# A change to a kernel

A Trainium2 kernel in raw Bass. Each change is traced through the code before it is run; then its result is given, and at the end why.

## The inputs

The reference program's inputs, by name, type and shape:

~~~text
x: float32 [64, 128, 256]
adj: float32 [64, 128, 128]
nodemask: float32 [64, 128]
L0_gnn_Wqk: float32 [256, 512]
L0_gnn_Wv: float32 [256, 256]
L1_gnn_W1: float32 [512, 256]
L1_gnn_b1: float32 [512]
L1_gnn_gamma: float32 [512]
L1_gnn_beta: float32 [512]
L1_gnn_W2: float32 [256, 512]
L1_gnn_b2: float32 [256]
~~~

## The kernel

This version passes the check below. Parts that the changes do not touch are left out, as marked.

~~~python
from contextlib import ExitStack
import concourse.bass as bass
from concourse import mybir
ALU = mybir.AluOpType
ACT = mybir.ActivationFunctionType
F32 = mybir.dt.float32
F32R = mybir.dt.float32r
BF16 = mybir.dt.bfloat16
AX_X = mybir.AxisListType.X
P = 128
EPS = 1e-5
class Group:
    def __init__(self, it, k):
        self.n = it * 2 + k
        self.half = it + k // 2
        self.par = k % 2
def wait(eng, sem, value):
    if isinstance(value, int) and value <= 0:
        return
    eng.wait_ge(sem, value)
def plain(eng, sem):
    eng.wait_ge(sem, 1)
def build_program(nc, x, adj, nodemask, Wqk, Wv, W1, b1, gamma, beta, W2, b2, out):
    B, N, D = x.shape
    DH = W1.shape[0]
    GR = 4
    NG = B // GR
    DC = D // P
    HC = DH // P
    GN = GR * N
    W2N = D + 2
    ALL = (0, 1, 2, 3)
    HALVES = ((0, 1), (2, 3))
    assert N == P and DC == 2 and HC == 4 and GN == 512 and NG % 2 == 0
    with ExitStack() as ctx:
        def sb(name, shape, dt=F32):
            return ctx.enter_context(nc.sbuf_tensor(name, shape, dt))
        def sem(name):
            return ctx.enter_context(nc.semaphore(name))
# ... lines 40 to 124 left out
        ps = ctx.enter_context(nc.psum_tensor("ps", [P, 8, 512], F32))
# ... lines 126 to 134 left out
        LAST_BANK = (0, 1, 2, 3)
        ps_c2 = ps[:, 6:8, :].rearrange("p a (b d) -> p (a b) d", d=D)
        s = {name: sem(name) for name in """
            wqk_loaded wv_loaded w1_loaded vec_loaded w2_loaded b2_loaded ident_zero ident_ready ones_ready consts_ready wqk_tr wqk_copied m_done vec_tr w1_tr w2_tr
            m_hi_ready m_lo_ready wv_hi_ready wv_lo_ready w1_hi_ready w1_lo_ready w2_hi_ready w2_lo_ready
            vec_ready beta_ready w2t_ready w2g_ready w2mean_done w2beta_done w2c_ready cbeta_ready
            xt_done ht_done t_done s_done pt_done v_done wt_done pcol_done g_done z_done w1_done w2_done qt_done c2_done
            xt_ready xt_hi_ready xt_lo_ready tt_ready am_ready w_ready wrow_ready wmax_ready wbias_ready e_ready
            einv_ready prow_ready pcol_ready
            hn_ready ht_ready cnt_ready cnt1_ready be_ready he_ready deg_ready deg1_ready dinv_ready dn_ready pn_ready
            rr_ready gp_ready gp_hi_ready gp_lo_ready r1_ready st1_ready mv1_ready ve1_ready rstd1_ready x1_ready
            zt_hi_ready zt_lo_ready h_ready h_hi_ready h_lo0_ready h_lo_ready sq_ready q1_ready q_ready ssq_ready
            hmu2_ready hvar_ready hve_ready rs_ready u0_ready u_ready u_hi_ready u_lo_ready
            base0_ready base_ready f_ready st2_ready mv2_ready ve2_ready rstd2_ready nmr_ready y_ready y2_ready
# ... lines 149 to 153 left out
        M_LOADS = 3
        block = ctx.enter_context(nc.Block())
        @block.sync
        def _(sp):
            def load(g):
                rows = bass.ds(g.n * GR, GR)
                sp.dma_start(x_in[:, g.par], x[rows].rearrange("b n d -> n b d")).then_inc(x_loaded[g.par], 16)
                sp.dma_start(a_in[:, g.par], adj[rows].rearrange("b n e -> n b e")).then_inc(a_loaded[g.par], 16)
                sp.dma_start(edge_in[:, g.par], adj[rows, 0, :].partition_broadcast(P)).then_inc(m_loaded[g.par], 16)
                sp.dma_start(mask_in[:, g.par], nodemask[rows].partition_broadcast(P)).then_inc(m_loaded[g.par], 16)
                sp.dma_start(mrow_in[:, g.par], nodemask[rows]).then_inc(m_loaded[g.par], 16)
            def load_over(old, new):
                wait(sp, s["mv1_ready"], old.n + 1)
                wait(sp, s["am_ready"], old.n + 1)
                load(new)
            def store(g):
                plain(sp, a_loaded[0])
                sp.wait_ge(s["y_ready"], g.n * GR + GR)
                sp.dma_start(out[bass.ds(g.n * GR, GR)].rearrange("b n d -> n b d"), y[:, g.par]).then_inc(
                    stored[g.par], 16)
            def store_last(g):
                for ks, written in zip(HALVES, (s["y_ready"], s["y2_ready"])):
                    sp.wait_ge(written, (g.n * GR if ks[0] == 0 else 0) + len(ks))
                    sp.dma_start(out[g.n * GR + ks[0]:g.n * GR + ks[-1] + 1].rearrange("b n d -> n b d"),
                                 y[:, g.par, ks[0]:ks[-1] + 1]).then_inc(stored[g.par], 16)
# ... lines 179 to 203 left out
        def _(pe):
            def split_product(o, w, m, first, last):
                for j, (a, b) in enumerate(((1, 0), (0, 1), (0, 0))):
                    mm = nc.tensor.matmul(o, w[a], m[b], start=first and j == 0, stop=last and j == 2)
                return mm
            def warm_up():
                pe.wait_ge(s["ident_ready"], 1)
                for i in range(12):
                    nc.tensor.transpose(ps[:, 7, (i % 4) * P:(i % 4 + 1) * P], ident[:], ident[:])
            def wqk_transposes():
                pe.wait_ge(s["wqk_loaded"], 16)
                for part in range(2):
                    for a in range(DC):
                        for c in range(DC):
                            mm = nc.tensor.transpose(ps[:, 4 + part, a * D + c * P:a * D + (c + 1) * P],
                                                     wqk_raw[:, c, part * D + a * P:part * D + (a + 1) * P], ident[:])
                    mm.then_inc(s["wqk_tr"], 1)
            def m_product():
                pe.wait_ge(s["wqk_copied"], 2)
                for c in range(DC):
                    for a in range(DC):
                        mm = nc.tensor.matmul(ps[:, 6, c * D:(c + 1) * D], wq_t[:, a, c * P:(c + 1) * P],
                                              wk_t[:, a, :], start=a == 0, stop=a == DC - 1)
                mm.then_inc(s["m_done"], 1)
            def w1_transposes():
                pe.wait_ge(s["w1_loaded"], 16)
                for c in range(DC):
                    for hc in range(HC):
                        mm = nc.tensor.transpose(ps[:, 4 + c, hc * P:(hc + 1) * P],
                                                 w1_raw[:, hc, c * P:(c + 1) * P], ident[:])
                mm.then_inc(s["w1_tr"], 1)
                pe.wait_ge(s["vec_loaded"], 16 * 3)
                nc.tensor.transpose(ps[:, 7, 0:3 * HC], vec_rows[:], ident[0:3 * HC, 0:3 * HC]).then_inc(
                    s["vec_tr"], 1)
            def w2_transposes():
                pe.wait_ge(s["w2_loaded"], 16)
                pe.wait_ge(s["vec_ready"], 1)
                for hc in range(HC):
                    for c in range(DC):
                        off = (hc % 2) * D + c * P
                        mm = nc.tensor.transpose(ps[:, 6 + hc // 2, off:off + P],
                                                 w2_raw[:, c, hc * P:(hc + 1) * P], ident[:])
                mm.then_inc(s["w2_tr"], 1)
            def w2_mean():
                pe.wait_ge(s["w1_lo_ready"], 1)
                pe.wait_ge(s["w2g_ready"], 1)
                for hc in range(HC):
                    mm = nc.tensor.matmul(ps[:, 4, 0:D], ones_mean[:], w2_g[:, hc, :], start=hc == 0,
                                          stop=hc == HC - 1)
                mm.then_inc(s["w2mean_done"], 1)
            def w2_beta():
                pe.wait_ge(s["w2t_ready"], 1)
                pe.wait_ge(s["beta_ready"], 1)
                for hc in range(HC):
                    mm = nc.tensor.matmul(ps[:, 5, 0:D], beta_rows[:, hc, :], w2_t[:, hc, :],
                                          start=hc == 0, stop=hc == HC - 1)
                mm.then_inc(s["w2beta_done"], 1)
            def transpose_inputs(m):
                pe.wait_ge(x_loaded[m.par], 16 * (m.half + 1))
                wait(pe, s["r1_ready"], m.n * GR)
                for c in range(DC):
                    for k in range(GR):
                        mm = nc.tensor.transpose(ps_xt[:, c, k * N:(k + 1) * N],
                                                 x_in[:, m.par, k, c * P:(c + 1) * P], ident[:])
                    mm.then_inc(s["xt_done"], 1)
            def transpose_incidence(m):
                pe.wait_ge(s["hn_ready"], m.n + 1)
                wait(pe, s["rr_ready"], m.n)
                wait(pe, s["ssq_ready"], m.n - 1)
                for k in range(GR):
                    mm = nc.tensor.transpose(ps_ht[:, k, :], hn[:, k, :], ident_bf[:])
                mm.then_inc(s["ht_done"], 1)
            def t_product(n):
                pe.wait_ge(s["xt_ready"], n.n * DC + DC)
                for c in range(DC):
                    pe.wait_ge(s["xt_lo_ready"], n.n * DC + c + 1)
                    for co in range(DC):
                        mm = split_product(ps_xt[:, co, :],
                                           (m_hi[:, c, co * P:(co + 1) * P], m_lo[:, c, co * P:(co + 1) * P]),
                                           (xt_hi[:, c, :], xt_lo[:, c, :]), c == 0, c == DC - 1)
                mm.then_inc(s["t_done"], 1)
            def s_product(n):
                pe.wait_ge(s["tt_ready"], n.n + 1)
                pe.wait_ge(s["xt_ready"], n.n * DC + DC)
                wait(pe, s["u0_ready"], n.n * GR - GR)
                for k in range(GR):
                    for c in range(DC):
                        mm = nc.tensor.matmul(ps_s[:, k, :], tt[:, c, k * N:(k + 1) * N], xt[:, c, k * N:(k + 1) * N],
                                              start=c == 0, stop=c == DC - 1)
                mm.then_inc(s["s_done"], 1)
            def p_transposes(n):
                pe.wait_ge(s["pn_ready"], n.n + 1)
                pe.wait_ge(s["ht_ready"], n.n + 1)
                for k in range(GR):
                    mm = nc.tensor.transpose(ps_pt[:, k, :], pn[:, k, :], ident[:])
                mm.then_inc(s["pt_done"], 1)
            def v_product(n, ks):
                for k in ks:
                    for c in range(DC):
                        mm = split_product(ps_v[:, k, :], (xt_hi[:, c, k * N:(k + 1) * N],
                                                           xt_lo[:, c, k * N:(k + 1) * N]),
                                           (wv_hi[:, c, :], wv_lo[:, c, :]), c == 0, c == DC - 1)
                    mm.then_inc(s["v_done"], 1)
            def w_transpose(n):
                pe.wait_ge(s["w_ready"], n.n * GR + GR)
                nc.tensor.transpose(ps[0:GR, 2, 0:N], w_col[:], ident[:]).then_inc(s["wt_done"], 1)
            def p_transpose(n):
                plain(pe, s["ident_ready"])
                pe.wait_ge(s["prow_ready"], n.n + 1)
                nc.tensor.transpose(ps[:, 2, N:N + GR], p_row[:], ident[0:GR, 0:GR]).then_inc(s["pcol_done"], 1)
            def g_product(n):
                pe.wait_ge(s["rr_ready"], n.n + 1)
                pe.wait_ge(s["pcol_ready"], n.n + 1)
                for k in range(GR):
                    mm = nc.tensor.matmul(ps_s[:, k, :], ht[:, k, :], rr[:, k, :], start=True, stop=True)
                mm.then_inc(s["g_done"], 1)
            def z_product(g):
                pe.wait_ge(s["gp_ready"], g.n + 1)
                wait(pe, s["u0_ready"], g.n * GR - 1)
                for k in range(GR):
                    pe.wait_ge(s["x1_ready"], g.n * GR + k + 1)
                    for c in range(DC):
                        mm = nc.tensor.matmul(ps_zt[:, c, k * N:(k + 1) * N], x1[:, g.par, k, c * P:(c + 1) * P],
                                              gp[:, g.par, k, :], start=True, stop=True)
                mm.then_inc(s["z_done"], 1)
            def w1_product(g):
                for hc in range(HC):
                    if hc == 2:
                        wait(pe, s["f_ready"], g.n * GR - GR)
                    for c in range(DC):
                        if hc == 0:
                            pe.wait_ge(s["zt_lo_ready"], g.n * DC + c + 1)
                        mm = split_product(ps[:, W1_BANK[hc], :],
                                           (w1_hi[:, c, hc * P:(hc + 1) * P], w1_lo[:, c, hc * P:(hc + 1) * P]),
                                           (zt_hi[:, c, :], zt_lo[:, c, :]), c == 0, c == DC - 1)
                    mm.then_inc(s["w1_done"], 1)
            def w2_product(g, n, k):
                if k == 2:
                    pe.wait_ge(s["u0_ready"], g.n * GR + 1)
                if k == 3:
                    pe.wait_ge(s["gp_ready"], n.n + 1)
                for hc in range(HC):
                    if k == 0:
                        pe.wait_ge(s["h_lo_ready" if hc else "h_lo0_ready"], g.n * (HC - 1) + hc if hc else g.n + 1)
                    if k == 0 and hc == HC - 1:
                        pe.wait_ge(s["h_ready"], g.n * HC + HC)
                    mm = split_product(ps[:, W2_BANK[k], 0:W2N],
                                       (h_hi[:, hc, k * N:(k + 1) * N], h_lo[:, hc, k * N:(k + 1) * N]),
                                       (w2_hi[:, hc, :], w2_lo[:, hc, :]), hc == 0, hc == HC - 1)
                mm.then_inc(s["w2_done"], 1)
            def q_transposes(g):
                pe.wait_ge(s["q_ready"], g.n + 1)
                pe.wait_ge(s["rr_ready"], g.n + 2)
                for k in range(GR):
                    mm = nc.tensor.transpose(ps_qt[:, k, :], q[:, k * N:(k + 1) * N], ident[:])
                mm.then_inc(s["qt_done"], 1)
            def q_last(g):
                pe.wait_ge(s["q_ready"], g.n + 1)
                for k in range(GR):
                    mm = nc.tensor.transpose(ps[:, 4, k * N:(k + 1) * N], q[:, k * N:(k + 1) * N], ident[:])
                mm.then_inc(s["qt_done"], 1)
            def w2_last(g):
                for hc in range(HC):
                    pe.wait_ge(s["h_lo_ready" if hc else "h_lo0_ready"], g.n * (HC - 1) + hc if hc else g.n + 1)
                    if hc == 0:
                        pe.wait_ge(s["r1_ready"], g.n * GR + GR)
                        pe.wait_ge(s["gp_ready"], g.n + 1)
                        pe.wait_ge(s["ssq_ready"], g.n)
                        pe.wait_ge(s["u0_ready"], g.n * GR)
                    for k in range(GR):
                        mm = split_product(ps[:, LAST_BANK[k], 0:W2N],
                                           (h_hi[:, hc, k * N:(k + 1) * N], h_lo[:, hc, k * N:(k + 1) * N]),
                                           (w2_hi[:, hc, :], w2_lo[:, hc, :]), hc == 0, hc == HC - 1)
                        if hc == HC - 1:
                            mm.then_inc(s["w2_done"], 1)
            def c2_product(g, h_group):
                pe.wait_ge(s["h_ready"], h_group.n * HC + HC)
                pe.wait_ge(s["gp_lo_ready"], g.n + 1)
                pe.wait_ge(s["u_lo_ready"], g.n + 1)
                for k in range(GR):
                    mm = split_product(ps_c2[:, k, :], (gp_hi[:, g.par, k, :], gp_lo[:, g.par, k, :]),
                                       (u_hi[:, k, :], u_lo[:, k, :]), True, True)
                mm.then_inc(s["c2_done"], GR)
            def c2_last(g, ks):
                for k in ks:
                    pe.wait_ge(s["u_ready"], g.n * GR + k + 1)
                    if k == 0:
                        pe.wait_ge(s["f_ready"], g.n * GR)
                    mm = nc.tensor.matmul(ps_c2[:, k, :], gp[:, g.par, k, :], u[:, k, :], start=True, stop=True)
                mm.then_inc(s["c2_done"], len(ks))
            def step(g, n, m, last):
                z_product(g)
                t_product(n)
                transpose_incidence(n)
                w1_product(g)
                s_product(n)
                p_transposes(n)
                v_product(n, (0, 1))
                w_transpose(n)
                v_product(n, (2, 3))
                if last:
                    c2_product(last, g)
                else:
                    pe.wait_ge(s["w2_lo_ready"], 1)
                p_transpose(n)
                w2_product(g, n, 0)
                g_product(n)
                w2_product(g, n, 1)
                w2_product(g, n, 2)
                if m:
                    transpose_inputs(m)
                q_transposes(g)
                w2_product(g, n, 3)
            first = Group(0, 0)
            warm_up()
            transpose_inputs(first)
            wqk_transposes()
            pe.wait_ge(s["ones_ready"], 1)
            transpose_incidence(first)
            m_product()
            w1_transposes()
            pe.wait_ge(s["m_lo_ready"], 1)
            t_product(first)
            w2_transposes()
            s_product(first)
            p_transposes(first)
            pe.wait_ge(s["wv_lo_ready"], 1)
            v_product(first, (0,))
            w_transpose(first)
            v_product(first, (1, 2, 3))
            p_transpose(first)
            g_product(first)
            w2_mean()
            transpose_inputs(Group(0, 1))
            w2_beta()
            pe.wait_ge(s["cbeta_ready"], 1)
            pe.wait_ge(s["w2c_ready"], 1)
            step(Group(0, 0), Group(0, 1), Group(0, 2), None)
            step(Group(0, 1), Group(0, 2), Group(0, 3), Group(0, 0))
            with pe.Fori(1, NG // 2 - 1) as it:
                for k in range(2):
                    step(Group(it, k), Group(it, k + 1), Group(it, k + 2), Group(it - 1, k + 1))
            step(Group(0, NG - 2), Group(0, NG - 1), None, Group(0, NG - 3))
            end = Group(0, NG - 1)
            z_product(end)
            w1_product(end)
            c2_product(Group(0, NG - 2), end)
            w2_last(end)
            q_last(end)
            for ks in HALVES:
                c2_last(end, ks)
        @block.scalar
        def _(act):
            def zt_high(g):
                act.wait_ge(s["z_done"], g.n + 1)
                for c in range(DC):
                    nc.scalar.copy(zt_hi[:, c, :], ps_zt[:, c, :]).then_inc(s["zt_hi_ready"], 1)
            def t_copy(n):
                act.wait_ge(s["t_done"], n.n + 1)
                nc.scalar.copy(tt[:], ps_xt).then_inc(s["tt_ready"], 1)
            def hidden(g, by_block=False):
                for hc in range(HC):
                    act.wait_ge(s["w1_done"], g.n * HC + hc + 1)
                    if hc == 0:
                        wait(act, s["h_lo0_ready"], g.n)
                    if hc == 1:
                        wait(act, s["h_lo_ready"], g.n * (HC - 1))
                    nc.scalar.activation(h[:, hc, :], ps[:, W1_BANK[hc], :], ACT.Relu,
                                         bias=vec_cols[:, hc:hc + 1]).then_inc(s["h_ready"], 1)
                    act.wait_ge(s["h_ready"], g.n * HC + hc + 1)
                    nc.scalar.copy(h_hi[:, hc, :], h[:, hc, :]).then_inc(s["h_hi_ready"], 1)
                    if by_block:
                        if hc == 0:
                            act.wait_ge(s["q1_ready"], g.n)
                        nc.scalar.activation(sq[:, hc, :], h[:, hc, :], ACT.Square).then_inc(s["sq_ready"], 1)
                if not by_block:
                    wait(act, s["q1_ready"], g.n)
                    nc.scalar.activation(sq[:], h[:], ACT.Square).then_inc(s["sq_ready"], HC)
            def final_norm(g, ks=ALL):
                act.wait_ge(s["nmr_ready"], g.n * GR + ks[-1] + 1)
                if ks[0] == 0:
                    wait(act, stored[g.par], 16 * g.half)
                for k in ks:
                    nc.scalar.activation(y[:, g.par, k, :], f[:, k, :], ACT.Identity, bias=nmr[:, k:k + 1],
                                         scale=rstd2[:, k:k + 1]).then_inc(s["y_ready"], 1)
            def softmax_exp(n):
                act.wait_ge(s["wbias_ready"], n.n + 1)
                nc.scalar.activation(e_row[:], w_row[:], ACT.Exp, bias=w_bias[:], scale=1.0 / 16.0,
                                     accum_out=e_sum[:]).then_inc(s["e_ready"], 1)
            def u_copy(g, ks=ALL, bank=W2_BANK):
                for k in ks:
                    act.wait_ge(s["w2_done"], g.n * GR + k + 1)
                    if k == 0:
                        wait(act, s["u_ready"], g.n * GR)
                    nc.scalar.copy(u0[:, k, :], ps[:, bank[k], 0:W2N]).then_inc(s["u0_ready"], 1)
            def u_high(g):
                act.wait_ge(s["u_ready"], g.n * GR + GR)
                wait(act, s["c2_done"], g.n * GR)
                nc.scalar.copy(u_hi[:], u[:]).then_inc(s["u_hi_ready"], 1)
            def g_copy(n):
                act.wait_ge(s["g_done"], n.n + 1)
                wait(act, s["c2_done"], n.n * GR - GR)
                nc.scalar.copy(gp[:, n.par], ps_s).then_inc(s["gp_ready"], 1)
            def g_high(n):
                act.wait_ge(s["gp_ready"], n.n + 1)
                nc.scalar.copy(gp_hi[:, n.par], gp[:, n.par]).then_inc(s["gp_hi_ready"], 1)
            def xt_copy(m, parts=("xt", "high")):
                if "xt" in parts:
                    for c in range(DC):
                        act.wait_ge(s["xt_done"], m.n * DC + c + 1)
                        nc.scalar.copy(xt[:, c, :], ps_xt[:, c, :]).then_inc(s["xt_ready"], 1)
                if "high" in parts:
                    for c in range(DC):
                        act.wait_ge(s["xt_ready"], m.n * DC + c + 1)
                        nc.scalar.copy(xt_hi[:, c, :], xt[:, c, :]).then_inc(s["xt_hi_ready"], 1)
            def step(g, n, m, last, old):
                zt_high(g)
                t_copy(n)
                if last:
                    u_high(last)
                hidden(g)
                softmax_exp(n)
                if old:
                    final_norm(old)
                u_copy(g, (0,))
                g_copy(n)
                g_high(n)
                u_copy(g, (1, 2))
                if m:
                    xt_copy(m)
                u_copy(g, (3,))
            def w2_scaled():
                act.wait_ge(s["w2_tr"], 1)
                nc.scalar.copy(w2_t, ps[:, 6:8, :].rearrange("p a (b d) -> p (a b) d", d=D)).then_inc(
                    s["w2t_ready"], 1)
                act.wait_ge(s["vec_ready"], 1)
                for hc in range(HC):
                    off = (hc % 2) * D
                    ins = nc.scalar.activation(w2_g[:, hc, :], ps[:, 6 + hc // 2, off:off + D], ACT.Copy,
                                               scale=vec_cols[:, HC + hc:HC + hc + 1])
                ins.then_inc(s["w2g_ready"], 1)
            act.dma_start(wqk_raw[:], Wqk.rearrange("(c p) a -> p c a", p=P)).then_inc(s["wqk_loaded"], 16)
            act.dma_start(wv_raw[:], Wv.rearrange("(c p) a -> p c a", p=P)).then_inc(s["wv_loaded"], 16)
            first = Group(0, 0)
            xt_copy(first, ("xt",))
            act.wait_ge(s["wqk_tr"], 1)
            nc.scalar.copy(wq_t, ps[:, 4, :].rearrange("p (a d) -> p a d", a=DC)).then_inc(s["wqk_copied"], 1)
            xt_copy(first, ("high",))
            act.wait_ge(s["m_done"], 1)
            nc.scalar.copy(m_hi[:], ps[:, 6, :].rearrange("p (a d) -> p a d", a=DC)).then_inc(s["m_hi_ready"], 1)
            act.wait_ge(s["wv_loaded"], 16)
            nc.scalar.copy(wv_hi[:], wv_raw[:]).then_inc(s["wv_hi_ready"], 1)
            act.wait_ge(s["w1_tr"], 1)
            nc.scalar.copy(w1_hi[:], ps[:, 4:6, :]).then_inc(s["w1_hi_ready"], 1)
            t_copy(first)
            w2_scaled()
            softmax_exp(first)
            g_copy(first)
            g_high(first)
            xt_copy(Group(0, 1))
            act.wait_ge(s["w2beta_done"], 1)
            nc.scalar.copy(cbeta[:], ps[:, 5, 0:D]).then_inc(s["cbeta_ready"], 1)
            act.wait_ge(s["consts_ready"], 1)
            act.wait_ge(s["w2c_ready"], 1)
            nc.scalar.copy(w2_hi[:, :, 0:D], w2_c[:]).then_inc(s["w2_hi_ready"], 1)
            step(Group(0, 0), Group(0, 1), Group(0, 2), None, None)
            step(Group(0, 1), Group(0, 2), Group(0, 3), Group(0, 0), None)
            with act.Fori(1, NG // 2 - 1) as it:
                for k in range(2):
                    step(Group(it, k), Group(it, k + 1), Group(it, k + 2), Group(it - 1, k + 1), Group(it - 1, k))
            step(Group(0, NG - 2), Group(0, NG - 1), None, Group(0, NG - 3), Group(0, NG - 4))
            end = Group(0, NG - 1)
            zt_high(end)
            u_high(Group(0, NG - 2))
            hidden(end, by_block=True)
            final_norm(Group(0, NG - 3))
            u_copy(end, ALL, LAST_BANK)
            final_norm(Group(0, NG - 2))
            final_norm(end, HALVES[0])
        @block.vector
        def _(dve):
            V = nc.vector
            def w1_low():
                dve.wait_ge(s["w1_hi_ready"], 1)
                V.tensor_tensor(w1_lo[:], ps[:, 4:6, :], w1_hi[:].bitcast(F32), ALU.subtract).then_inc(
                    s["w1_lo_ready"], 1)
            def w2_centred():
                dve.wait_ge(s["w2mean_done"], 1)
                dve.wait_ge(s["w2g_ready"], 1)
                V.tensor_tensor(w2_c[:], w2_g, ps[:, 4, 0:D].unsqueeze(1).to_broadcast([P, HC, D]),
                                ALU.subtract).then_inc(s["w2c_ready"], 1)
            def xt_low(m):
                for c in range(DC):
                    dve.wait_ge(s["xt_hi_ready"], m.n * DC + c + 1)
                    V.tensor_tensor(xt_lo[:, c, :], xt[:, c, :], xt_hi[:, c, :].bitcast(F32),
                                    ALU.subtract).then_inc(s["xt_lo_ready"], 1)
            def final_sum(g, ks=ALL):
                part = slice(ks[0], ks[-1] + 1)
                done = g.n * GR + ks[-1] + 1
                dve.wait_ge(s["c2_done"], done)
                dve.wait_ge(s["base_ready"], g.n + 1)
                if ks[0] == 0:
                    wait(dve, s["y_ready"], g.n * GR)
                V.tensor_tensor(f[:, part], ps_c2[:, part], base[:, part], ALU.add).then_inc(s["f_ready"], len(ks))
            def final_stats(g, ks=ALL):
                part = slice(ks[0], ks[-1] + 1)
                done = g.n * GR + ks[-1] + 1
                dve.wait_ge(s["f_ready"], done)
                for k in ks:
                    ins = V.bn_stats(st2[:, k, :], f[:, k, :])
                ins.then_inc(s["st2_ready"], len(ks))
                plain(dve, s["vec_ready"])
                dve.wait_ge(s["st2_ready"], done)
                for k in ks:
                    ins = V.bn_aggr(mv2[:, k, :], st2[:, k, :])
                ins.then_inc(s["mv2_ready"], len(ks))
                dve.wait_ge(s["mv2_ready"], done)
                V.tensor_scalar(ve2[:, part], mv2[:, part, 1], EPS, None, ALU.add).then_inc(s["ve2_ready"], len(ks))
            def final_bias(g, ks=ALL):
                part = slice(ks[0], ks[-1] + 1)
                dve.wait_ge(s["rstd2_ready"], g.n * GR + ks[-1] + 1)
                V.scalar_tensor_tensor(out=nmr[:, part], in0=mv2[:, part, 0], scalar=-1.0, in1=rstd2[:, part],
                                       op0=ALU.mult, op1=ALU.mult).then_inc(s["nmr_ready"], len(ks))
            def zt_low(g):
                for c in range(DC):
                    dve.wait_ge(s["zt_hi_ready"], g.n * DC + c + 1)
                    V.tensor_tensor(zt_lo[:, c, :], ps_zt[:, c, :], zt_hi[:, c, :].bitcast(F32),
                                    ALU.subtract).then_inc(s["zt_lo_ready"], 1)
            def incidence(m):
                dve.wait_ge(a_loaded[m.par], 16 * (m.half + 1))
                wait(dve, s["pn_ready"], m.n)
                wait(dve, s["ht_done"], m.n)
                V.tensor_scalar(hn[:], a_in[:, m.par], 0.0, None, ALU.not_equal).then_inc(s["hn_ready"], 1)
            def edge_sizes(n):
                dve.wait_ge(s["ht_done"], n.n + 1)
                wait(dve, s["g_done"], n.n)
                V.tensor_copy(ht[:], ps_ht).then_inc(s["ht_ready"], 1)
                dve.wait_ge(s["ht_ready"], n.n + 1)
                V.tensor_reduce(cnt[:], ht[:], AX_X, ALU.add).then_inc(s["cnt_ready"], 1)
                dve.wait_ge(s["cnt_ready"], n.n + 1)
                V.tensor_scalar(cnt1[:], cnt[:], 1.0, None, ALU.max).then_inc(s["cnt1_ready"], 1)
                dve.wait_ge(s["cnt1_ready"], n.n + 1)
                V.reciprocal(be[:], cnt1[:]).then_inc(s["be_ready"], 1)
            def degrees(n):
                dve.wait_ge(s["he_ready"], n.n + 1)
                V.tensor_reduce(deg[:], he[:], AX_X, ALU.add).then_inc(s["deg_ready"], 1)
                dve.wait_ge(s["deg_ready"], n.n + 1)
                V.scalar_tensor_tensor(out=deg1[:], in0=deg[:], scalar=0.0, in1=deg[:], op0=ALU.is_le,
                                       op1=ALU.max).then_inc(s["deg1_ready"], 1)
                dve.wait_ge(s["deg1_ready"], n.n + 1)
                V.reciprocal(deg_inv[:], deg1[:]).then_inc(s["dinv_ready"], 1)
                dve.wait_ge(s["dinv_ready"], n.n + 1)
                V.scalar_tensor_tensor(out=dn[:], in0=deg[:], scalar=0.0, in1=deg_inv[:], op0=ALU.is_gt,
                                       op1=ALU.mult).then_inc(s["dn_ready"], 1)
            def hidden_low(g, hc):
                dve.wait_ge(s["h_hi_ready"], g.n * HC + hc + 1)
                V.tensor_tensor(h_lo[:, hc, :], h[:, hc, :], h_hi[:, hc, :].bitcast(F32),
                                ALU.subtract).then_inc(s["h_lo_ready"], 1)
            def dots(n):
                dve.wait_ge(s["am_ready"], n.n + 1)
                dve.wait_ge(s["s_done"], n.n + 1)
                for k in range(GR):
                    V.tensor_tensor_reduce(dot_junk[:, k, :], ps_s[:, k, :], am[:, k, :], 1.0, 0.0, ALU.mult, ALU.add,
                                           w_col[:, k:k + 1]).then_inc(s["w_ready"], 1)
            def r_scale(n):
                dve.wait_ge(s["pt_done"], n.n + 1)
                dve.wait_ge(s["be_ready"], n.n + 1)
                V.tensor_tensor(rr[:], ps_pt, be[:].unsqueeze(2).to_broadcast([P, GR, N]),
                                ALU.mult).then_inc(s["rr_ready"], 1)
            def softmax_max(n):
                dve.wait_ge(s["wt_done"], n.n + 1)
                V.tensor_tensor(w_row[:], ps[0:GR, 2, 0:N], mrow_in[:, n.par], ALU.mult).then_inc(s["wrow_ready"], 1)
                dve.wait_ge(s["wrow_ready"], n.n + 1)
                V.tensor_reduce(w_max[:], w_row[:], AX_X, ALU.max).then_inc(s["wmax_ready"], 1)
                dve.wait_ge(s["wmax_ready"], n.n + 1)
                V.tensor_scalar(w_bias[:], w_max[:], -1.0 / 16.0, None, ALU.mult).then_inc(s["wbias_ready"], 1)
            def softmax_scale(n):
                dve.wait_ge(s["e_ready"], n.n + 1)
                V.reciprocal(e_inv[:], e_sum[:]).then_inc(s["einv_ready"], 1)
                dve.wait_ge(s["einv_ready"], n.n + 1)
                V.tensor_scalar(p_row[:], e_row[:], e_inv[:], None, ALU.mult).then_inc(s["prow_ready"], 1)
            def residual(n):
                dve.wait_ge(s["pcol_done"], n.n + 1)
                V.tensor_copy(p_col[:], ps[:, 2, N:N + GR]).then_inc(s["pcol_ready"], 1)
                dve.wait_ge(s["pcol_ready"], n.n + 1)
                for k in range(GR):
                    dve.wait_ge(s["v_done"], n.n * GR + k + 1)
                    V.scalar_tensor_tensor(out=r1[:, k, :], in0=ps_v[:, k, :], scalar=p_col[:, k:k + 1],
                                           in1=x_in[:, n.par, k, :], op0=ALU.mult,
                                           op1=ALU.add).then_inc(s["r1_ready"], 1)
            def x1_stats(n):
                for k in range(GR):
                    dve.wait_ge(s["r1_ready"], n.n * GR + k + 1)
                    V.bn_stats(st1[:, k, :], r1[:, k, :]).then_inc(s["st1_ready"], 1)
            def x1_aggregate(n):
                plain(dve, s["vec_ready"])
                dve.wait_ge(s["st1_ready"], n.n * GR + GR)
                for k in range(GR):
                    ins = V.bn_aggr(mv1[:, k, :], st1[:, k, :])
                ins.then_inc(s["mv1_ready"], 1)
                dve.wait_ge(s["mv1_ready"], n.n + 1)
                V.tensor_scalar(ve1[:], mv1[:, :, 1], EPS, None, ALU.add).then_inc(s["ve1_ready"], 1)
            def x1_apply(n):
                dve.wait_ge(s["rstd1_ready"], n.n + 1)
                wait(dve, s["base_ready"], n.n - 1)
                for k in range(GR):
                    V.tensor_scalar(x1[:, n.par, k, :], r1[:, k, :], mv1[:, k, 0:1], rstd1[:, k:k + 1],
                                    ALU.subtract, ALU.mult).then_inc(s["x1_ready"], 1)
            def square_sums(g, q_t):
                dve.wait_ge(s["qt_done"], g.n + 1)
                V.tensor_reduce(ssq[:], q_t, AX_X, ALU.add).then_inc(s["ssq_ready"], 1)
            def square_blocks(g, half):
                dve.wait_ge(s["sq_ready"], g.n * HC + 2 * half + 2)
                V.tensor_tensor(q1[:, half, :], sq[:, 2 * half, :], sq[:, 2 * half + 1, :], ALU.add).then_inc(
                    s["q1_ready"], 1)
                if half == 1:
                    dve.wait_ge(s["q1_ready"], g.n + 2)
                    V.tensor_tensor(q[:], q1[:, 0, :], q1[:, 1, :], ALU.add).then_inc(s["q_ready"], 1)
            def hidden_stats(g, ks=ALL):
                part = slice(ks[0], ks[-1] + 1)
                done = g.n * GR + ks[-1] + 1
                dve.wait_ge(s["u0_ready"], done)
                V.scalar_tensor_tensor(out=hmu2[:, part], in0=u0[:, part, D], scalar=-1.0, in1=u0[:, part, D],
                                       op0=ALU.mult, op1=ALU.mult).then_inc(s["hmu2_ready"], len(ks))
                dve.wait_ge(s["hmu2_ready"], done)
                V.scalar_tensor_tensor(out=hvar[:, part], in0=ssq[:, part], scalar=1.0 / DH, in1=hmu2[:, part],
                                       op0=ALU.mult, op1=ALU.add).then_inc(s["hvar_ready"], len(ks))
                dve.wait_ge(s["hvar_ready"], done)
                V.tensor_scalar(hve[:, part], hvar[:, part], 0.0, EPS, ALU.max, ALU.add).then_inc(
                    s["hve_ready"], len(ks))
            def u_rows(g, ks=ALL):
                dve.wait_ge(s["rs_ready"], g.n * GR + ks[-1] + 1)
                if ks[0] == 0:
                    wait(dve, s["u_lo_ready"], g.n)
                for k in ks:
                    V.scalar_tensor_tensor(out=u[:, k, :], in0=u0[:, k, 0:D], scalar=rs[:, k:k + 1], in1=cbeta[:],
                                           op0=ALU.mult, op1=ALU.add).then_inc(s["u_ready"], 1)
            def step(g, n, m, last, old):
                zt_low(g)
                if last:
                    u_rows(last)
                edge_sizes(n)
                if old:
                    final_sum(old)
                degrees(n)
                if old:
                    final_stats(old)
                for hc in range(1, HC):
                    hidden_low(g, hc)
                dots(n)
                softmax_max(n)
                r_scale(n)
                if old:
                    final_bias(old)
                softmax_scale(n)
                if m:
                    incidence(m)
                residual(n)
                x1_stats(n)
                x1_aggregate(n)
                x1_apply(n)
                if m:
                    xt_low(m)
                square_sums(g, ps_qt)
                hidden_stats(g)
            first = Group(0, 0)
            dve.wait_ge(s["wqk_tr"], 2)
            V.tensor_copy(wk_t, ps[:, 5, :].rearrange("p (a d) -> p a d", a=DC)).then_inc(s["wqk_copied"], 1)
            incidence(first)
            xt_low(first)
            edge_sizes(first)
            dve.wait_ge(s["m_hi_ready"], 1)
            V.tensor_tensor(m_lo[:], ps[:, 6, :].rearrange("p (a d) -> p a d", a=DC), m_hi[:].bitcast(F32),
                            ALU.subtract).then_inc(s["m_lo_ready"], 1)
            dve.wait_ge(s["vec_tr"], 1)
            V.tensor_copy(vec_cols[:], ps[:, 7, 0:3 * HC]).then_inc(s["vec_ready"], 1)
            degrees(first)
            w1_low()
            dots(first)
            softmax_max(first)
            r_scale(first)
            softmax_scale(first)
            incidence(Group(0, 1))
            residual(first)
            x1_stats(first)
            x1_aggregate(first)
            w2_centred()
            x1_apply(first)
            xt_low(Group(0, 1))
            dve.wait_ge(s["cbeta_ready"], 1)
            step(Group(0, 0), Group(0, 1), Group(0, 2), None, None)
            step(Group(0, 1), Group(0, 2), Group(0, 3), Group(0, 0), None)
            with dve.Fori(1, NG // 2 - 1) as it:
                for k in range(2):
                    step(Group(it, k), Group(it, k + 1), Group(it, k + 2), Group(it - 1, k + 1), Group(it - 1, k))
            step(Group(0, NG - 2), Group(0, NG - 1), None, Group(0, NG - 3), Group(0, NG - 4))
            end = Group(0, NG - 1)
            zt_low(end)
            u_rows(Group(0, NG - 2))
            final_sum(Group(0, NG - 3))
            final_stats(Group(0, NG - 3))
            for hc in range(1, HC):
                hidden_low(end, hc)
                if hc == 1:
                    final_bias(Group(0, NG - 3))
                if hc == 2:
                    square_blocks(end, 0)
            square_blocks(end, 1)
            final_sum(Group(0, NG - 2))
            final_stats(Group(0, NG - 2))
            square_sums(end, ps[:, 4, :].rearrange("p (g n) -> p g n", g=GR))
            for ks in HALVES:
                hidden_stats(end, ks)
            final_bias(Group(0, NG - 2))
            for ks in HALVES:
                u_rows(end, ks)
            for ks in HALVES:
                final_sum(end, ks)
                final_stats(end, ks)
            final_bias(end, HALVES[0])
            dve.wait_ge(s["rstd2_ready"], end.n * GR + GR)
            dve.wait_ge(stored[end.par], 16 * end.half)
            for k in HALVES[1]:
                V.tensor_scalar(y[:, end.par, k, :], f[:, k, :], mv2[:, k, 0:1], rstd2[:, k:k + 1], ALU.subtract,
                                ALU.mult).then_inc(s["y2_ready"], 1)
        @block.gpsimd
        def _(pool):
            Q = nc.gpsimd
            def setup():
                Q.memset(ident[:], 0.0).then_inc(s["ident_zero"], 1)
                pool.wait_ge(s["ident_zero"], 1)
                Q.affine_select(out=ident[:], in_=ident[:], compare_op=ALU.not_equal, fill=1.0, base=0,
                                pattern=[[-1, P]], channel_multiplier=1).then_inc(s["ident_ready"], 1)
                pool.wait_ge(s["ident_ready"], 1)
                Q.memset(ones[:], 1.0)
                Q.memset(neg_half[:], -0.5)
                Q.tensor_copy(ident_bf[:], ident[:]).then_inc(s["ones_ready"], 1)
                Q.memset(w2_hi[:, :, D:W2N].bitcast(F32), 1.0 / DH)
                Q.memset(w2_lo[:, :, D:W2N].bitcast(F32), 0.0)
                Q.memset(ones_mean[:], 1.0 / DH).then_inc(s["consts_ready"], 1)
            def weight_parts():
                pool.wait_ge(s["wv_hi_ready"], 1)
                Q.tensor_tensor(wv_lo[:], wv_raw[:], wv_hi[:].bitcast(F32), ALU.subtract).then_inc(s["wv_lo_ready"], 1)
                pool.wait_ge(s["vec_ready"], 1)
                Q.tensor_tensor(beta_rows, vec_cols[:, 2 * HC:3 * HC].unsqueeze(2).to_broadcast([P, HC, P]),
                                ones[:].unsqueeze(1).to_broadcast([P, HC, P]), ALU.mult).then_inc(s["beta_ready"], 1)
            def w2_low():
                pool.wait_ge(s["w2_hi_ready"], 1)
                Q.tensor_tensor(w2_lo[:, :, 0:D], w2_c[:], w2_hi[:, :, 0:D].bitcast(F32),
                                ALU.subtract).then_inc(s["w2_lo_ready"], 1)
            def masked_adj(n):
                pool.wait_ge(m_loaded[n.par], 16 * M_LOADS * (n.half + 1))
                wait(pool, s["w_ready"], n.n * GR)
                Q.tensor_tensor(am[:], a_in[:, n.par], mask_in[:, n.par], ALU.mult).then_inc(s["am_ready"], 1)
            def base_rows_0(g):
                pool.wait_ge(s["x1_ready"], g.n * GR + GR)
                Q.tensor_tensor(base0[:], x1[:, g.par], b2_rows[:].unsqueeze(1).to_broadcast([P, GR, D]),
                                ALU.add).then_inc(s["base0_ready"], 1)
            def base_rows(g):
                pool.wait_ge(s["base0_ready"], g.n + 1)
                wait(pool, s["f_ready"], g.n * GR)
                Q.tensor_tensor(base[:], base0[:], x1[:, g.par], ALU.add).then_inc(s["base_ready"], 1)
            def final_rstd(g, ks=ALL):
                part = slice(ks[0], ks[-1] + 1)
                pool.wait_ge(s["ve2_ready"], g.n * GR + ks[-1] + 1)
                if ks[0] == 0:
                    wait(pool, s["y_ready"], g.n * GR)
                Q.tensor_tensor(rstd2[:, part], ve2[:, part], neg_half[:, part], ALU.pow).then_inc(
                    s["rstd2_ready"], len(ks))
            def edge_weights(n):
                pool.wait_ge(m_loaded[n.par], 16 * M_LOADS * (n.half + 1))
                pool.wait_ge(s["hn_ready"], n.n + 1)
                wait(pool, s["deg_ready"], n.n)
                Q.tensor_tensor(he[:], hn[:], edge_in[:, n.par], ALU.mult).then_inc(s["he_ready"], 1)
            def scaled_incidence(n):
                pool.wait_ge(s["dn_ready"], n.n + 1)
                wait(pool, s["pt_done"], n.n)
                Q.tensor_tensor(pn[:], hn[:], dn[:].unsqueeze(2).to_broadcast([P, GR, N]),
                                ALU.mult).then_inc(s["pn_ready"], 1)
            def square_blocks(g):
                pool.wait_ge(s["sq_ready"], g.n * HC + HC)
                Q.tensor_tensor(q1[:], sq[:, 0:2, :], sq[:, 2:4, :], ALU.add).then_inc(s["q1_ready"], 1)
                pool.wait_ge(s["q1_ready"], g.n + 1)
                wait(pool, s["qt_done"], g.n)
                Q.tensor_tensor(q[:], q1[:, 0, :], q1[:, 1, :], ALU.add).then_inc(s["q_ready"], 1)
            def hidden_low_0(g):
                pool.wait_ge(s["h_hi_ready"], g.n * HC + 1)
                Q.tensor_tensor(h_lo[:, 0, :], h[:, 0, :], h_hi[:, 0, :].bitcast(F32),
                                ALU.subtract).then_inc(s["h_lo0_ready"], 1)
            def u_low(g):
                pool.wait_ge(s["u_hi_ready"], g.n + 1)
                Q.tensor_tensor(u_lo[:], u[:], u_hi[:].bitcast(F32), ALU.subtract).then_inc(s["u_lo_ready"], 1)
            def g_low(n):
                pool.wait_ge(s["gp_hi_ready"], n.n + 1)
                Q.tensor_tensor(gp_lo[:, n.par], gp[:, n.par], gp_hi[:, n.par].bitcast(F32),
                                ALU.subtract).then_inc(s["gp_lo_ready"], 1)
            def hidden_rstd(g, ks=ALL):
                part = slice(ks[0], ks[-1] + 1)
                pool.wait_ge(s["hve_ready"], g.n * GR + ks[-1] + 1)
                if ks[0] == 0:
                    wait(pool, s["u_ready"], g.n * GR)
                Q.tensor_tensor(rs[:, part], hve[:, part], neg_half[:, part], ALU.pow).then_inc(
                    s["rs_ready"], len(ks))
            def x1_rstd(n):
                pool.wait_ge(s["ve1_ready"], n.n + 1)
                Q.tensor_tensor(rstd1[:], ve1[:], neg_half[:], ALU.pow).then_inc(s["rstd1_ready"], 1)
            def step(g, n, last, old):
                edge_weights(n)
                masked_adj(n)
                if last:
                    u_low(last)
                hidden_low_0(g)
                scaled_incidence(n)
                if old:
                    final_rstd(old)
                if last:
                    base_rows_0(last)
                    base_rows(last)
                square_blocks(g)
                x1_rstd(n)
                g_low(n)
                hidden_rstd(g)
            setup()
            first = Group(0, 0)
            edge_weights(first)
            weight_parts()
            scaled_incidence(first)
            masked_adj(first)
            x1_rstd(first)
            g_low(first)
            w2_low()
            pool.wait_ge(s["b2_loaded"], 16)
            step(Group(0, 0), Group(0, 1), None, None)
            step(Group(0, 1), Group(0, 2), Group(0, 0), None)
            with pool.Fori(1, NG // 2 - 1) as it:
                for k in range(2):
                    step(Group(it, k), Group(it, k + 1), Group(it - 1, k + 1), Group(it - 1, k))
            step(Group(0, NG - 2), Group(0, NG - 1), Group(0, NG - 3), Group(0, NG - 4))
            end = Group(0, NG - 1)
            u_low(Group(0, NG - 2))
            hidden_low_0(end)
            final_rstd(Group(0, NG - 3))
            base_rows_0(Group(0, NG - 2))
            base_rows(Group(0, NG - 2))
            final_rstd(Group(0, NG - 2))
            base_rows_0(end)
            for ks in HALVES:
                hidden_rstd(end, ks)
            base_rows(end)
            for ks in HALVES:
                final_rstd(end, ks)
_INS = ['x', 'adj', 'nodemask', 'L0_gnn_Wqk', 'L0_gnn_Wv', 'L1_gnn_W1', 'L1_gnn_b1', 'L1_gnn_gamma', 'L1_gnn_beta',
        'L1_gnn_W2', 'L1_gnn_b2']
def kernel(**inputs):
    import numpy as _np
    import concourse.bacc as _bacc
    from concourse import mybir as _mybir
    from concourse.bass_utils import run_bass_kernel_spmd as _run
    nc = _bacc.Bacc("TRN2", target_bir_lowering=False, num_devices=1)
    arrays, args = {}, []
    for name in _INS:
        a = _np.ascontiguousarray(inputs[name])
        arrays[f"in_{name}"] = a
        args.append(nc.dram_tensor(f"in_{name}", a.shape, _mybir.dt.from_np(a.dtype), kind="ExternalInput").ap())
    shape = inputs['x'].shape
    args.append(nc.dram_tensor("out_x", shape, _mybir.dt.float32, kind="ExternalOutput").ap())
    build_program(nc, *args)
    r = _run(nc, [arrays], core_ids=[0])
    return r.results[0]["out_x"]
~~~

## The check

Each version is built for the chip and then run in the instruction-level simulator with its race detector on. The run must end, and the outputs must be finite and agree with the reference within bounds. A version can fail by a data race, a semaphore race, a deadlock, NaN or inf, wrong values, a read of memory that it has not written, or a refusal by the build. The simulator fills memory that was never written with NaN and refuses most reads of bytes that still belong to an earlier tile. The race detector takes semaphore waits and drains, with what follows from them, as order. Queue order serves between TensorE's matmuls and transposes, except in the row-tile case below; on another engine it does not order a compute instruction's write after an earlier compute instruction's read, whatever the distance. It also counts as data races, when nothing orders them, two engines on one PSUM bank and 32-partition quadrant, reads included; two matmuls from different row tiles of one tiling mode into one bank and quadrant; and two Pool instructions in which different Q7 cores both read or both write the same 16 partitions, the cores being counted from each operand's start partition. A wait on an engine's compute instruction covers its earlier compute instructions. Most reads of SBUF or PSUM bytes last written under another tensor's name are refused, padding included.

## Change 1, to the kernel above

~~~diff
--- before.py
+++ after.py
@@ -364,6 +364,8 @@
                 mm.then_inc(s["qt_done"], 1)
             def w2_last(g):
                 for hc in range(HC):
+                    if hc == HC - 1:
+                        q_last(g)
                     pe.wait_ge(s["h_lo_ready" if hc else "h_lo0_ready"], g.n * (HC - 1) + hc if hc else g.n + 1)
                     if hc == 0:
                         pe.wait_ge(s["r1_ready"], g.n * GR + GR)
@@ -384,7 +386,9 @@
                     mm = split_product(ps_c2[:, k, :], (gp_hi[:, g.par, k, :], gp_lo[:, g.par, k, :]),
                                        (u_hi[:, k, :], u_lo[:, k, :]), True, True)
                 mm.then_inc(s["c2_done"], GR)
-            def c2_last(g, ks):
+            def c2_last(g, ks, h_group=None):
+                if h_group:
+                    pe.wait_ge(s["h_ready"], h_group.n * HC + HC)
                 for k in ks:
                     pe.wait_ge(s["u_ready"], g.n * GR + k + 1)
                     if k == 0:
@@ -447,9 +451,8 @@
             end = Group(0, NG - 1)
             z_product(end)
             w1_product(end)
-            c2_product(Group(0, NG - 2), end)
+            c2_last(Group(0, NG - 2), ALL, end)
             w2_last(end)
-            q_last(end)
             for ks in HALVES:
                 c2_last(end, ks)
         @block.scalar
@@ -574,7 +577,6 @@
             step(Group(0, NG - 2), Group(0, NG - 1), None, Group(0, NG - 3), Group(0, NG - 4))
             end = Group(0, NG - 1)
             zt_high(end)
-            u_high(Group(0, NG - 2))
             hidden(end, by_block=True)
             final_norm(Group(0, NG - 3))
             u_copy(end, ALL, LAST_BANK)
@@ -731,27 +733,30 @@
                 dve.wait_ge(s["hvar_ready"], done)
                 V.tensor_scalar(hve[:, part], hvar[:, part], 0.0, EPS, ALU.max, ALU.add).then_inc(
                     s["hve_ready"], len(ks))
-            def u_rows(g, ks=ALL):
+            def u_rows(g, ks=ALL, before=None):
                 dve.wait_ge(s["rs_ready"], g.n * GR + ks[-1] + 1)
-                if ks[0] == 0:
+                if before:
+                    dve.wait_ge(s["c2_done"], before.n * GR + GR)
+                elif ks[0] == 0:
                     wait(dve, s["u_lo_ready"], g.n)
                 for k in ks:
                     V.scalar_tensor_tensor(out=u[:, k, :], in0=u0[:, k, 0:D], scalar=rs[:, k:k + 1], in1=cbeta[:],
                                            op0=ALU.mult, op1=ALU.add).then_inc(s["u_ready"], 1)
             def step(g, n, m, last, old):
                 zt_low(g)
+                if old:
+                    final_sum(old)
                 if last:
                     u_rows(last)
+                degrees(n)
                 edge_sizes(n)
                 if old:
-                    final_sum(old)
-                degrees(n)
-                if old:
                     final_stats(old)
-                for hc in range(1, HC):
-                    hidden_low(g, hc)
+                hidden_low(g, 1)
+                hidden_low(g, 2)
                 dots(n)
                 softmax_max(n)
+                hidden_low(g, 3)
                 r_scale(n)
                 if old:
                     final_bias(old)
@@ -799,24 +804,23 @@
             step(Group(0, NG - 2), Group(0, NG - 1), None, Group(0, NG - 3), Group(0, NG - 4))
             end = Group(0, NG - 1)
             zt_low(end)
+            final_sum(Group(0, NG - 3))
             u_rows(Group(0, NG - 2))
-            final_sum(Group(0, NG - 3))
             final_stats(Group(0, NG - 3))
-            for hc in range(1, HC):
-                hidden_low(end, hc)
-                if hc == 1:
-                    final_bias(Group(0, NG - 3))
-                if hc == 2:
-                    square_blocks(end, 0)
+            hidden_low(end, 1)
+            final_bias(Group(0, NG - 3))
+            square_blocks(end, 0)
+            hidden_low(end, 2)
+            final_sum(Group(0, NG - 2))
+            hidden_low(end, 3)
             square_blocks(end, 1)
-            final_sum(Group(0, NG - 2))
             final_stats(Group(0, NG - 2))
             square_sums(end, ps[:, 4, :].rearrange("p (g n) -> p g n", g=GR))
             for ks in HALVES:
                 hidden_stats(end, ks)
             final_bias(Group(0, NG - 2))
             for ks in HALVES:
-                u_rows(end, ks)
+                u_rows(end, ks, Group(0, NG - 2))
             for ks in HALVES:
                 final_sum(end, ks)
                 final_stats(end, ks)
@@ -912,8 +916,8 @@
                 masked_adj(n)
                 if last:
                     u_low(last)
+                scaled_incidence(n)
                 hidden_low_0(g)
-                scaled_incidence(n)
                 if old:
                     final_rstd(old)
                 if last:
@@ -940,7 +944,6 @@
                     step(Group(it, k), Group(it, k + 1), Group(it - 1, k + 1), Group(it - 1, k))
             step(Group(0, NG - 2), Group(0, NG - 1), Group(0, NG - 3), Group(0, NG - 4))
             end = Group(0, NG - 1)
-            u_low(Group(0, NG - 2))
             hidden_low_0(end)
             final_rstd(Group(0, NG - 3))
             base_rows_0(Group(0, NG - 2))
~~~

### Trace

1. Hunks in order.
 - PE `w2_last`: at `hc == HC - 1` calls `q_last(g)` (bank 4, `q_ready`, `qt_done`).
 - PE `c2_last`: optional `h_group` adds a wait on `h_ready`.
 - PE tail: `c2_product(NG-2, end)` becomes `c2_last(NG-2, ALL, end)` (banks 6 and 7, `gp`, `u`, `c2_done`); the trailing `q_last` goes.
 - ACT tail: `u_high(NG-2)` removed (`u_hi`, `u_hi_ready`).
 - DVE `u_rows`: `before` swaps the `u_lo_ready` wait for `c2_done`.
 - DVE `step`: `final_sum(old)` ahead of `u_rows`; `degrees` ahead of `edge_sizes`; `hidden_low(g, 3)` after `softmax_max`.
 - DVE tail: `final_sum(NG-3)` first; `final_bias`, `square_blocks`, `final_sum(NG-2)` interleaved with `hidden_low`; `u_rows(end, ks, Group(0, NG - 2))`.
 - Pool `step`: `scaled_incidence` ahead of `hidden_low_0`. Pool tail: `u_low(NG-2)` removed.

2. Bank aliases such as `ps_xt`, `ps_s`, `W1_BANK` and `W2_BANK` are in lines left out. The waits suggest a map: `w1_product` waits for `f_ready` at hc 2, so hc 2 and 3 would be `ps_c2`'s banks 6 and 7; k 2 of `w2_product` waits for `u0` of k 0. That map is inference only.

3. `final_sum(old)` earlier, middle trip g = 5, old = 3. It waits for `c2_done` 16, produced by `c2_product(3)` in PE step 4; `base_ready` 4, from Pool step 4; `y_ready` 12, from ACT step 4's `final_norm(2)`. None depends on DVE step 5. PE's hc 2 wait there is `f_ready` 16, supplied by this very instruction. Overwriting `f` is guarded by the `y_ready` wait, and that ACT work waited for `nmr_ready`, which lies behind DVE's earlier reads of `f`. For g = 0 and 1, `old` is None. No cycle and no lost guard.

4. `degrees(n)` before `edge_sizes(n)`: did `degrees` lean on the `ht_done` or `g_done` waits? It writes `deg`, `deg1`, `deg_inv` and `dn`. Pool reads `dn` in `scaled_incidence(n-1)`; `degrees(n)` waits for `he_ready` n+1, incremented by Pool's later `edge_weights(n)`, and a wait on a compute instruction covers earlier compute instructions of that engine. Pool had waited for `dn_ready` n, so DVE's old reads of `deg` and `deg_inv` are covered too. `he` needs only `hn_ready`, `m_loaded` and `deg_ready` n, all older. In `edge_sizes`, `ht` keeps its `g_done` wait, and `g_done` follows `rr_ready`, covering the last read of `be`.

5. `scaled_incidence` before `hidden_low_0` on Pool. It needs `dn_ready` n+1 and `pt_done` n. DVE reaches `degrees` after `zt_low`, `final_sum` and `u_rows`; these need prior-step Pool work (`rs_ready`, `u_lo_ready`, `base_ready`) and ACT's `zt_high`. None needs this step's `h_lo0_ready`. Pool's preceding `u_low(last)` needs `u_hi` and so `u_rows`, which stands before `degrees`. No loop.

6. `hidden_low(g, 3)` after `softmax_max`. Previously `w_ready` implied that ACT had finished all four hidden blocks; now it implies blocks 0 to 2 only. Could `w_transpose` into bank 2, or `v_product` 2 and 3, collide with ACT's read of `W1_BANK[3]`? `v_product` 0 and 1 and `s_product` are issued without any wait on block 3 even before the change. On the inferred map block 3 is bank 7, apart from `w_transpose`'s bank 2 and from `ps_v`, which shares with `ps_xt` (`transpose_inputs` waits for `r1_ready`). The two writers of `ps_c2` against hidden reads carry `pe.wait_ge(s["h_ready"], h_group.n * HC + HC)`.

7. Can PE starve `hidden_low(g, 3)`? `softmax_max` needs `wt_done`, reached after `p_transposes` (`pn_ready`, `ht_ready`) and `v_product` 0 and 1. No h_lo wait comes before `w2_product(g, n, 0)`, which sits after `p_transpose`. ACT's `hidden(g)` waits for the previous group's `h_lo_ready`, so `h_hi` 3 arrives. `h_lo`'s old PE readers are behind `w2_done`, taken by ACT's `u_copy` 3 before this group's `h_hi`.

8. Tail `c2_last(NG-2, ALL, end)`. Waits: `h_ready` end·4+4 releases ACT's reads; `u_ready` (NG-2)·4+k+1 gives each row block; `f_ready` (NG-2)·4 releases `final_sum(NG-3)`'s reads. `gp` of NG-2 was already awaited by `z_product(NG-2)`. `c2_done` goes from (NG-2)·4 by `len(ks)` = 4 to (NG-1)·4, as `final_sum(NG-2)` expects. The operands are those of the existing `c2_last(end, ...)`, in the unsplit dtype, so precision does not fall.

9. Waits gone with `u_high` and `u_low`: `u_ready` and `c2_done` on ACT, `u_hi_ready` on Pool. `u_copy(end)` has its own `u_ready` g.n·4 wait; `hidden_rstd(end)` its own too. Does anything still wait for `u_lo_ready` NG-1? Only `u_rows(end)`, now on `c2_done` (NG-1)·4, which orders overwriting `u` after PE's reads. `u_rows(NG-2)` wants `u_lo_ready` NG-2, supplied by Pool's last `step`.

10. Deadlock in the tail? DVE: `hidden_low` 1, then `final_bias(NG-3)` needs Pool's `final_rstd(NG-3)`, behind `hidden_low_0(end)` and fed by `final_stats(NG-3)` issued earlier. `final_sum(NG-2)` needs `c2_done`, whose PE product precedes `w2_last` and needs no `h_lo`; `y_ready` (NG-2)·4 from `final_norm(NG-3)`, whose `nmr` is already issued; and `base_ready` NG-1, before Pool's wait for the next `ve2`. Then `hidden_low` 3 and `q`. All advance.

11. `q_last` inside `w2_last`: after hc 2, PE waits for `q_ready`, which needs nothing from `w2_last`. Its transposes write bank 4, while the open groups are in banks 0 to 3; the Trainium skill's PSUM page limits a `first_mm` clear to its own bank, so partial sums survive. Earlier bank-4 hidden reads precede `sq_ready`, hence `q_ready`; `u0_ready` end·4 covers `u_copy`.

12. `square_blocks(end, 0)` writes `q1`: Pool's last read of it precedes `final_rstd(NG-3)`, covered by `final_bias` just before. Counts: Pool leaves `q1_ready` at NG-1, DVE adds two, matching g.n+2 = NG+1. `mv2` and `ve2` in `final_stats(NG-2)` are guarded through `y_ready` and `rstd2_ready`.

13. No fault was found. The riskiest changes are the `hidden_low` 3 delay, resting partly on unseen bank aliases, and the new `u` reuse, closed by `dve.wait_ge(s["c2_done"], before.n * GR + GR)`. The forecast is that the version passes.

Verdict before the run: it passes the check (chance of passing: 88 in 100).

### Result

The version passed the check.

## Why change 1 passed

A near version deadlocked:

~~~text
DeadlockException: Deadlock detected!
simulate(): machine quiescent with 9 timeline(s) still parked — deadlock:
  The program has branches, so an instruction said to be still to come may never run.
  Core 0: DVE is stuck at I-2780 (TensorScalarPtr, kernel.py:741): u_lo_ready (Sem197) is 14 and must be >= 15. Everything found on this core that adds to it has run; PL I-3035 (TensorTensor, kernel.py:897) is the last in program order.
  Core 0: PE is stuck at I-1525 (EventSemaphore, just before kernel.py:396): u_ready (Sem195) is 60 and must be >= 61. DVE I-2780 (TensorScalarPtr, kernel.py:741) would add 1, but DVE is stuck at it; 3 more instructions would add to it.
[cut]
~~~

From that version to this one:

~~~diff
--- before.py
+++ after.py
@@ -734,7 +734,9 @@
                 V.tensor_scalar(hve[:, part], hvar[:, part], 0.0, EPS, ALU.max, ALU.add).then_inc(
                     s["hve_ready"], len(ks))
-            def u_rows(g, ks=ALL):
+            def u_rows(g, ks=ALL, before=None):
                 dve.wait_ge(s["rs_ready"], g.n * GR + ks[-1] + 1)
-                if ks[0] == 0:
+                if before:
+                    dve.wait_ge(s["c2_done"], before.n * GR + GR)
+                elif ks[0] == 0:
                     wait(dve, s["u_lo_ready"], g.n)
                 for k in ks:
@@ -819,5 +821,5 @@
             final_bias(Group(0, NG - 2))
             for ks in HALVES:
-                u_rows(end, ks)
+                u_rows(end, ks, Group(0, NG - 2))
             for ks in HALVES:
                 final_sum(end, ks)
~~~

The weakest place is the reuse of `u` in the tail. The change removes `u_low(Group(0, NG - 2))`, so Pool increments `u_lo_ready` only inside `step`, for groups 0 to NG-3: NG-2 times. `u_rows(end)` used to wait for `end.n`, which is NG-1. The near version's message shows that shortfall: `u_lo_ready` "is 14 and must be >= 15", and every instruction that adds to it has run. So NG is 16.

PE is parked behind it. `c2_last(end, ...)` wants `u_ready` at 15*4+0+1 = 61, while it stands at 60, and the stuck DVE instruction is the next that adds.

The lines that differ are `if before:` with `dve.wait_ge(s["c2_done"], before.n * GR + GR)`, and the call that passes `Group(0, NG - 2)`. The target is 14*4+4 = 60. `c2_last(Group(0, NG - 2), ALL, end)`, issued ahead of `w2_last`, raises `c2_done` from 56 to 60 and needs only earlier work.

The same wait keeps `u` from being overwritten before PE's matmuls have read it, because the new product reads `u` directly. It repeats an order that DVE already has: `final_sum(Group(0, NG - 2))`, issued earlier on DVE, waits for `c2_done` at the same 60, so by the code dropping the new wait would leave that pair ordered (not run). The rule comes from the code and the message: a wait's target must be reachable by the increments that remain.

The trace in hindsight. The forecast was right. Step 9 decided it: it asked who still waits for `u_lo_ready` NG-1 and found only `u_rows(end)`, now on `c2_done` (NG-1)·4. With NG = 16 these are 15 and 60, and the near run's 14 against 15 confirms the count. Step 8's rise of `c2_done` by 4, to 60, and step 12's `q1_ready` of 15+2 = 17 recount correctly. Steps 2 and 6, and the bank-4 remark in step 11, rested partly on bank aliases left out. The pass settles the doubt over delaying `hidden_low(g, 3)` for the simulator, as well as step 10's deadlock question; it settles nothing about the chip.

To carry over. When a producer call is removed for one group in a pipeline's tail, recount the final value of its semaphore against every remaining wait. A wait that also guarded buffer reuse should move to the completion of the new reader.
